# A change to a kernel

A Trainium2 kernel in raw Bass. Each change is traced through the code before it is run; then its result is given, and at the end why.

## The inputs

The reference program's inputs, by name, type and shape:

~~~text
x: float32 [16, 256, 512]
ctx_1024: float32 [16, 256, 512]
g_xattn: float32 [1]
g_ffn: float32 [1]
L0_xattn_igate_w: float32 [8, 1536]
L0_xattn_igate_b: float32 [8]
L0_xattn_fgate_w: float32 [8, 1536]
L0_xattn_fgate_b: float32 [8]
L0_xattn_ln_scale: float32 [512]
L0_ffn_router_w: float32 [16, 512]
L0_ffn_expert_gate: float32 [16, 512, 256]
L0_ffn_expert_up: float32 [16, 512, 256]
L0_ffn_expert_down: float32 [16, 256, 512]
L0_ffn_shared_gate: float32 [512, 512]
L0_ffn_shared_up: float32 [512, 512]
L0_ffn_shared_down: float32 [512, 512]
~~~

## The kernel

This version passes the check below. Parts that the changes do not touch are left out, as marked.

~~~python
from contextlib import ExitStack
# ... lines 2 to 7 stand in the diff
ALU = mybir.AluOpType
ACT = mybir.ActivationFunctionType
AX_X = mybir.AxisListType.X
P = 128
B, S, D = 16, 256, 512
# ... lines 13 to 18 stand in the diff
ST = S // P
NT = T // P
DC = D // P
IC = I // P
SC = IS // P
# ... lines 24 to 27 left out
CAP = T + P
# ... lines 29 to 35 stand in the diff
class Event:
    def __init__(self, sem, per=1, start=0):
        self.sem, self.per, self.start = sem, per, start
    def upto(self, n, k=None):
        value = n * self.per + (self.per if k is None else k)
        if isinstance(value, int) and value <= 0:
            return 0
        return value + self.start
class Item:
    def __init__(self, i, offset):
        self.i, self.offset = i, offset
        self.n = i * 2 + offset
        self.half = i + offset // 2
        self.par = offset % 2
    def __add__(self, k):
        return Item(self.i, self.offset + k)
def flamingo_kernel(nc, x, ctx_in, g_xattn, g_ffn, igate_w, igate_b, fgate_w, fgate_b, ln_scale,
# ... lines 53 to 56 left out
    out_tok = out.rearrange("b s d -> (b s) d")
    routed_x = nc.dram_tensor("routed_x", (DUMP + P, D), F32).ap()
    routed_y = nc.dram_tensor("routed_y", (TILES * P, D), F32).ap()
    with ExitStack() as stack:
        def sb(name, shape, dt=F32):
            return stack.enter_context(nc.sbuf_tensor(name, shape, dt))
        def event(name, per=1, start=0):
            return Event(stack.enter_context(nc.semaphore(name)), per, start)
        bank = [stack.enter_context(nc.psum_tensor(f"bank{n}", [P, 512], F32)) for n in range(8)]
        TP, SM, MB, QK, HO, FF = bank[0], bank[1], bank[2:4], bank[4:6], bank[6], bank[7]
# ... lines 67 to 69 left out
        one = sb("one", [P, 1])
# ... lines 71 to 75 left out
        expert_row = sb("expert_row", [P, E])
# ... lines 77 to 99 stand in the diff
        ln_var = sb("ln_var", [P, ST])
# ... lines 101 to 107 left out
        max_mid = sb("max_mid", [NH, S], BF16)
        max_rest = sb("max_rest", [NH, S])
# ... lines 110 to 122 stand in the diff
        h_rstd = sb("h_rstd", [P, ST])
# ... lines 124 to 126 left out
        x2_rstd = sb("x2_rstd", [P, ST])
# ... lines 128 to 134 stand in the diff
        top_at = sb("top_at", [P, ST, TOPK])
        one_hot = sb("one_hot", [P, ST, TOPK, E])
# ... lines 137 to 145 left out
        place_pick = sb("place_pick", [P, ST * TOPK, E])
# ... lines 147 to 155 stand in the diff
        count = sb("count", [P, E])
# ... lines 157 to 167 left out
        y_slot_f = sb("y_slot_f", [P, B * ST * TOPK])
        y_slot = sb("y_slot", [P, B * ST * TOPK], U32)
# ... lines 170 to 183 stand in the diff
        stood = event("stood")
        act_const = event("act_const")
        wT_made = event("wT_made")
        wT_copied = event("wT_copied")
# ... lines 188 to 211 left out
        qk_made = event("qk_made", NH)
# ... lines 213 to 215 left out
        pv_made = event("pv_made", NH)
# ... lines 217 to 219 left out
        x2_made = event("x2_made", ST)
# ... lines 221 to 226 stand in the diff
        gap_made = event("gap_made")
# ... lines 228 to 239 left out
        sh_act_made = event("sh_act_made", SC)
        sh_down_made = event("sh_down_made", ST)
# ... lines 242 to 245 left out
        tables_made = event("tables_made")
# ... lines 247 to 257 stand in the diff
        act_made = event("act_made")
        act_turned = event("act_turned")
        actT_made = event("actT_made")
        y_made = event("y_made", start=1)
# ... lines 262 to 266 left out
        fin_made = event("fin_made")
        out_stored = [event(f"out_stored{k}", 16) for k in range(4)]
        N_SMALL = 8
        N_SHARED = 3
        def apart(eng):
            eng.sem_inc(stood.sem, 1)
        block = stack.enter_context(nc.Block())
        @block.sync
        def _(sp):
            def load_x(b):
                sp.dma_start(base_out[:, bass.ds(b.n * ST, ST), :],
                             x_tok[bass.ds(b.n, 1)].rearrange("a p j d -> (a p) j d")).then_inc(x_in[b.par].sem, 16)
            def load_ctx(b):
                sp.dma_start(cs_in[:, b.par, :, :], c_tok[bass.ds(b.n, 1)].rearrange("a p j d -> (a p) j d")
                             ).then_inc(c_in[b.par].sem, 16)
# ... lines 282 to 287 stand in the diff
                    sp.wait_ge(ctxT_made.sem, ctxT_made.upto(b.n - 2))
                    apart(sp)
                    sp.wait_ge(v_made.sem, v_made.upto(b.n - 2))
                    apart(sp)
                    load_ctx(b)
                    sp.wait_ge(x_in[b.par].sem, x_in[b.par].upto(b.half - 1))
                    apart(sp)
                    load_x(b)
            def load_tile(n, k):
                row = sp.value_load(row_tab[0:1, bass.ds(n, 1)], min_val=0, max_val=DUMP)
                sp.dma_start(xt[:, k, :], routed_x[bass.ds(row, P), :]).then_inc(xt_in[k].sem, 16)
            sp.wait_ge(pads_made.sem, pads_made.upto(0))
            with sp.Fori(0, E) as e:
                row = sp.value_load(pad_tab[0:1, bass.ds(e, 1)], min_val=0, max_val=DUMP - P)
                sp.dma_start(routed_x[bass.ds(row, P), :], zeros[:, :]).then_inc(padded.sem, 16)
            sp.dma_start(routed_x[DUMP:DUMP + P, :], zeros[:, :]).then_inc(padded.sem, 16)
            sp.wait_ge(tables_made.sem, tables_made.upto(0))
            for par in range(2):
                sp.wait_ge(scattered[par].sem, scattered[par].upto(B // 2 - 1))
            sp.wait_ge(padded.sem, padded.upto(E))
            for n in range(XRING - 1):
                load_tile(n, n)
            def store_tile(t, par):
                sp.wait_ge(y_copied.sem, y_copied.upto(t))
                apart(sp)
                sp.dma_start(routed_y[bass.ds(t * P, P), :], y_out[:, par, :]).then_inc(y_stored[par].sem, 16)
            def turn(n, k, ahead=True):
                if ahead:
                    sp.wait_ge(xt_turned.sem, xt_turned.upto(n - 1))
                    apart(sp)
                    load_tile(n + XRING - 1, (k + XRING - 1) % XRING)
                store_tile(n, k % 2)
# ... lines 320 to 326 left out
            for n in range(TILES - XRING, TILES):
                turn(n, n % XRING, n + XRING - 1 < TILES)
            with sp.Fori(0, NT // 4) as i:
# ... lines 330 to 336 stand in the diff
        def _(pool):
# ... lines 338 to 372 left out
                         allow_small_or_imprecise_dtypes=True))
# ... lines 374 to 388 stand in the diff
                apart(pool)
                g.tensor_copy(v_aug[:, b.par, :, :, 0:DH],
                              cs_in[:, b.par, :, :].rearrange("p j (h d) -> p j h d", h=NH)
                              ).then_inc(v_made.sem, 1)
            def scatter(b):
                pool.wait_ge(slots_made.sem, slots_made.upto(b.n))
                apart(pool)
                for j in range(ST):
                    for k in range(TOPK):
                        c = j * TOPK + k
                        pool.indirect_dma_start(
                            out=routed_x, in_=x2n[:, b.par, j, :], in_offset=None,
                            out_offset=bass.IndirectOffsetOnAxis(ap=slot_u[:, b.par, c:c + 1], axis=0),
                        ).then_inc(scattered[b.par].sem, 16)
            def rstd(b, made, var, to, told):
                pool.wait_ge(made.sem, made.upto(b.n))
                g.tensor_tensor(to[:, :], var[:, :], minus_half[:, :], ALU.pow).then_inc(told.sem, 1)
            def stats(b):
                rstd(b, ln_var_made, ln_var, ln_rstd, ln_rstd_made)
            def h_stats(b):
# ... lines 409 to 418 stand in the diff
                if rest and route:
# ... lines 420 to 425 stand in the diff
            step(Item(0, 0), route=False, rest=False)
            step(Item(0, 1), rest=False)
# ... lines 428 to 430 left out
                step(Item(i, 4))
# ... lines 432 to 454 stand in the diff
                pool.wait_ge(y_at_made.sem, y_at_made.upto(n))
# ... lines 456 to 462 stand in the diff
                gather(k, k)
            with pool.Fori(1, NT // 4) as i:
                for k in range(4):
                    pool.wait_ge(fin_made.sem, fin_made.upto(i * 4 + k - 4))
                    gather(i * 4 + k, k)
        @block.scalar
        def _(act):
# ... lines 470 to 478 left out
            ]
# ... lines 480 to 486 stand in the diff
            def turn_out(j, to):
                return s.copy(to[:, :, j * P:(j + 1) * P], TP[:, :].rearrange("p (c t) -> p c t", c=DC))
            def turn_ctx(b, j):
                act.wait_ge(ctx_turned.sem, ctx_turned.upto(b.n, j + 1))
                act.wait_ge(qk_made.sem, qk_made.upto(b.n - 2))
                turn_out(j, ctxT[:, b.par]).then_inc(ctxT_made.sem, 1)
            def turn_x(b, j):
                act.wait_ge(xn_turned.sem, xn_turned.upto(b.n, j + 1))
                turn_out(j, xnT[:, b.par]).then_inc(xnT_made.sem, 1)
# ... lines 496 to 502 stand in the diff
                act.wait_ge(f_exp_made.sem, f_exp_made.upto(b.n))
# ... lines 504 to 521 left out
            def shared(b, m):
# ... lines 523 to 544 stand in the diff
                    turn_x(F, 0)
# ... lines 546 to 563 left out
                if route:
                    shared(G, 0)
# ... lines 566 to 575 stand in the diff
            with act.Fori(0, (B - 4) // 2) as i:
                step(Item(i, 3))
                step(Item(i, 4))
# ... lines 579 to 587 stand in the diff
                             ).then_inc(act_tanh_made.sem, 1)
            def copy_y(t):
                act.wait_ge(y_made.sem, y_made.upto(t.n))
                act.wait_ge(y_stored[t.par].sem, y_stored[t.par].upto(t.half - 1))
                s.copy(y_out[:, t.par, :], bank[5 + t.par][:, :]).then_inc(y_copied.sem, 1)
            def expert_step(t, ahead2=True, ahead1=True):
                if ahead2:
                    copy_x(t + 2)
                if ahead1:
                    tanh_gate(t + 1)
                copy_y(t)
# ... lines 599 to 609 left out
        def _(pe):
            mm, tr = nc.tensor.matmul, nc.tensor.transpose
            pe.wait_ge(pool_const.sem, POOL_CONSTS)
            pe.wait_ge(small_in.sem, small_in.upto(N_SMALL - 1))
            for c in range(3 * DC):
                tr(SM[:, c * 16:(c + 1) * 16], gate_rows[:, c * P:(c + 1) * P], ident[0:2 * NH, 0:2 * NH])
            for c in range(DC):
# ... lines 617 to 630 stand in the diff
                    pe.wait_ge(xnT_made.sem, xnT_made.upto(B - 1))
                turn_tile(x2n[:, b.par, j, :]).then_inc(x2_turned.sem, 1)
            def turn_ctx(b, j):
# ... lines 634 to 640 stand in the diff
                pe.wait_ge(ctxT_made.sem, ctxT_made.upto(b.n))
                pe.wait_ge(xnT_made.sem, xnT_made.upto(b.n, j))
                turn_tile(xn[:, j, :]).then_inc(xn_turned.sem, 1)
            def gates_pe(b):
# ... lines 645 to 647 left out
                for c in range(2 * DC):
                    src = (xnT if c < DC else ctxT)[:, b.par, c % DC, :]
                    last = mm(SM[0:FG + NH, 0:S], gate_wT[:, c, :], src, start=(c == 0), stop=(c == 2 * DC - 1))
                last.then_inc(gates_made.sem, 1)
            def columns(b, route):
# ... lines 653 to 658 left out
                for j in range(ST):
                    last = tr(row_columns[:, j, :], key_max[:, j * P:(j + 1) * P], ident[0:FG + NH, 0:FG + NH])
                last.then_inc(columns_turned.sem, 1)
            def head(b, h):
# ... lines 663 to 674 left out
                for at, n in ((0, S), (S, P)):
                    mm(MB[k][:, at:at + n], head_sel[0:96, h, :], max_parts[0:96, b.par, S - n:S],
                       start=True, stop=False)
                    last = mm(MB[k][:, at:at + P], identb[:, :], mask_b[:, :], start=False, stop=True)
                last.then_inc(max_spread.sem, 1)
            def pv(b, h):
# ... lines 681 to 689 left out
                mm(HO[:, r + VW:r + 2 * VW], cmat[:, k, S:TRI], v_aug[:, b.par, 1, h, :],
                   start=False, stop=True).then_inc(pv_made.sem, 1)
            def rank(b, front, attend):
# ... lines 693 to 698 left out
                mm(SM[:, 0:E], ones_b[:, :], taken[:, b.par, :], start=False, stop=True)
                mm(SM[:, E:2 * E], before_b[:, :], chosen[:, 1, :], start=True, stop=False)
# ... lines 701 to 708 stand in the diff
                    pe.wait_ge(base_made.sem, base_made.upto(b.n - 1))
                if m == 0:
                    pe.wait_ge(place_step.sem, place_step.upto(b.n - 1, 1))
                    if front:
# ... lines 713 to 723 stand in the diff
            def shared_down(b, j):
                pe.wait_ge(sh_act_made.sem, sh_act_made.upto(b.n))
# ... lines 726 to 733 stand in the diff
                pe.wait_ge(place_step.sem, place_step.upto(B - 1, 1))
                mm(SM[:, 0:E], ones_b[:, :], taken[:, B % 2, :], start=True, stop=True).then_inc(counts_made.sem, 1)
            def step(t, front=True, attend=True, route=True, rest=True):
                F, A, G, H = t + 1, t, t + -1, t + -2
# ... lines 738 to 807 left out
            tr(SM[0:1, 0:P], tile_info[:, 2:3], ident[:, :])
            tr(SM[0:1, P:2 * P], tile_info[:, 3:4], ident[:, :]).then_inc(tables_turned.sem, 1)
# ... lines 810 to 816 stand in the diff
            def expert_of(t):
# ... lines 818 to 829 stand in the diff
                pe.wait_ge(actT_made.sem, actT_made.upto(t.n - 1))
                for c in range(IC):
                    last = tr(bank[4][:, c * P:(c + 1) * P], act_a[:, t.par, c * P:(c + 1) * P], ident[:, :])
                last.then_inc(act_turned.sem, 1)
            def down(t):
                slot = pe.snap(expert_of(t) % RING)
# ... lines 836 to 844 stand in the diff
                    e = expert_of(t + 1)
                    slot = pe.snap(e % RING)
                if ahead2:
                    turn_rows(lap * 16 + 16, t + 2, k)
                turn_act(t)
                if ahead1:
                    gate_up(t + 1, e, slot)
                down(t)
            pe.sem_inc(y_made.sem, y_made.start)
# ... lines 854 to 866 left out
        def _(dve):
            v = nc.vector
            pe_w = SM[:, 0:(3 * DC + DC) * 16].rearrange("p (c n) -> p c n", n=16)
            dve.wait_ge(wT_made.sem, 1)
# ... lines 871 to 878 stand in the diff
                                ).then_inc(wT_copied.sem, 1)
# ... lines 880 to 886 stand in the diff
# ... lines 887 to 898 left out
            def norm_front(b):
                dve.wait_ge(ln_rstd_made.sem, ln_rstd_made.upto(b.n))
                dve.wait_ge(xn_turned.sem, xn_turned.upto(b.n - 1))
                for j in range(ST):
                    v.tensor_scalar(xn[:, j, :], base_tile(b, j), ln_mv[:, j, 0:1], ln_rstd[:, j:j + 1],
                                    ALU.subtract, ALU.mult).then_inc(xn_made.sem, 1)
# ... lines 905 to 1016 left out
            def top(b):
# ... lines 1018 to 1051 left out
                v.tensor_scalar(all_w[:, bass.ds(b.n, 1), :].rearrange("p a n -> p (a n)"),
                                top_w[:, :, :].rearrange("p j k -> p (j k)"), tanh_g[:, 1:2], None,
                                ALU.mult).then_inc(route_kept.sem, 1)
# ... lines 1055 to 1057 left out
            def rank(b):
# ... lines 1059 to 1067 left out
                v.tensor_reduce(slot_f[:, :], place_pick[:, :, :], AX_X, ALU.add).then_inc(place_step.sem, 1)
# ... lines 1069 to 1071 left out
                v.tensor_copy(all_slot[:, bass.ds(b.n, 1), :].rearrange("p a n -> p (a n)"), slot_f[:, :]
# ... lines 1073 to 1085 stand in the diff
                                       ALU.mult, ALU.add
# ... lines 1087 to 1098 left out
            def step(t, front=True, attend=True, route=True, rest=True):
                F, A, G, H = t + 1, t, t + -1, t + -2
# ... lines 1101 to 1132 left out
                if rest:
                    shared_down(H, 1)
                if front:
# ... lines 1136 to 1142 stand in the diff
                    out_pair(A, 2)
# ... lines 1144 to 1160 left out
                if attend:
                    out_pair(A, 3)
# ... lines 1163 to 1168 stand in the diff
                step(Item(i, 3))
# ... lines 1170 to 1188 left out
            assert steps[0] == TABLE_STEPS
            v.tensor_copy(first_tab[:, :], tile_first[0:1, :])
# ... lines 1191 to 1196 stand in the diff
                v.scalar_tensor_tensor(act_g[:, t.par, :], act_t[:, t.par, :], 1.0,
                                       bank[2 + t.par][:, 0:I], ALU.add, ALU.mult
# ... lines 1199 to 1202 left out
                                       ).then_inc(act_made.sem, 1)
# ... lines 1204 to 1214 stand in the diff
            then(v.tensor_scalar(shift[:, :], tile_first[:, :], float(P), None, ALU.mult))
# ... lines 1216 to 1222 left out
            then(v.tensor_copy(y_slot[:, :], y_slot_f[:, :]))
# ... lines 1224 to 1244 stand in the diff
            for k in range(4):
# ... lines 1246 to 1277 left out
~~~

## The check

Each version is built for the chip and then run in the instruction-level simulator with its race detector on. The run must end, and the outputs must be finite and agree with the reference within bounds. A version can fail by a data race, a semaphore race, a deadlock, NaN or inf, wrong values, a read of memory that it has not written, or a refusal by the build. The simulator fills memory that was never written with NaN and refuses most reads of bytes that still belong to an earlier tile.

## Change 1, to the kernel above

~~~diff
--- before.py
+++ after.py
@@ -2,6 +2,7 @@
 import concourse.bass as bass
 from concourse import mybir
 F32 = mybir.dt.float32
+F32R = mybir.dt.float32r
 BF16 = mybir.dt.bfloat16
 I32 = mybir.dt.int32
 U32 = mybir.dt.uint32
@@ -13,6 +14,7 @@
 NH, DH = 8, 64
 E, I = 16, 256
 IS = 512
+PARTS = ((0, 0), (0, 1), (1, 0))
 FG = 32
 TOPK = 2
 T = B * S
@@ -29,7 +31,7 @@
 DUMP = E * CAP
 TILES = (T * TOPK + E * (P - 1)) // P
 TILES += TILES % 2
-RING = 4
+RING = 2
 XRING = 4
 TRI = S + P
 VW = DH + 1
@@ -77,23 +79,24 @@
         part_no = sb("part_no", [P, 1])
         minus_half = sb("minus_half", [P, ST])
         gate_wT = sb("gate_wT", [P, 2 * DC, FG + NH])
-        router_wT = sb("router_wT", [P, DC, E])
+        router_wT = sb("router_wT", [P, 2, DC, E], F32R)
         gate_bias = sb("gate_bias", [P, 1])
         ln_row = sb("ln_row", [P, D])
         g_col = sb("g_col", [P, 2])
         tanh_g = sb("tanh_g", [P, 2])
         EW = DC * 2 * I + IC * D
-        w_ring = sb("w_ring", [P, RING, EW])
-        w_gu = w_ring[:, :, 0:DC * 2 * I].rearrange("p r (c i) -> p r c i", c=DC)
-        w_dn = w_ring[:, :, DC * 2 * I:EW].rearrange("p r (c d) -> p r c d", c=IC)
-        sh_w = w_ring[:, 2:4, :].rearrange("p r n -> p (r n)").rearrange("p (w c i) -> p w c i", w=3, c=DC)
-        sh_gate, sh_up, sh_down = (sh_w[:, k] for k in range(3))
-        last_w = w_ring[:, 0:2, :].rearrange("p r n -> p (r n)")
-        xt = sb("xt", [P, XRING, D])
+        w_ring = sb("w_ring", [P, RING, 2, EW], F32R)
+        w_gu = w_ring[:, :, :, 0:DC * 2 * I].rearrange("p r h (c i) -> p r h c i", c=DC)
+        w_dn = w_ring[:, :, :, DC * 2 * I:EW].rearrange("p r h (c d) -> p r h c d", c=IC)
+        sh_flat = w_ring[:, :, :, :].rearrange("p r h n -> p r (h n)")
+        sh_w = sh_flat.rearrange("p r (w c i) -> p r w c i", w=3, c=DC)
+        sh_gate, sh_up, sh_down = (sh_w[:, :, k] for k in range(3))
+        area = [sb("area0", [P, EW]), sb("area1", [P, 2 * ST * NH * VW + 4 * TRI])]
+        assert 2 * ST * NH * VW + 4 * TRI >= EW and 2 * DC * S + ST * D == EW
         cs_in = sb("cs_in", [P, 2, ST, D])
-        v_aug = sb("v_aug", [P, 2, ST, NH, VW])
+        v_aug = area[1][:, 0:2 * ST * NH * VW].rearrange("p (a j h w) -> p a j h w", a=2, j=ST, h=NH)
         xn = sb("xn", [P, ST, D])
-        xnT = sb("xnT", [P, 2, DC, S])
+        xnT = area[0][:, 0:2 * DC * S].rearrange("p (a c s) -> p a c s", a=2, c=DC)
         ctxT = sb("ctxT", [P, 2, DC, S])
         ln_stat = sb("ln_stat", [P, ST, 6])
         ln_mv = sb("ln_mv", [P, ST, 2])
@@ -110,13 +113,13 @@
         max_parts = sb("max_parts", [P, 2, S], BF16)
         max_log = sb("max_log", [P, ST, NH])
         norm_floor = sb("norm_floor", [P, 2, ST, NH])
-        decay = sb("decay", [P, 2, TRI])
-        cmat = sb("cmat", [P, 2, TRI])
+        scores = area[1][:, 2 * ST * NH * VW:].rearrange("p (a n) -> p a n", a=4)
+        decay, cmat = scores[:, 0:2], scores[:, 2:4]
         norm = sb("norm", [P, 2, ST])
         norm_abs = sb("norm_abs", [P, 2, ST])
         norm_e = sb("norm_e", [P, 2, ST])
         norm_inv = sb("norm_inv", [P, 2, ST])
-        heads = sb("heads", [P, ST, D])
+        heads = area[0][:, 2 * DC * S:EW].rearrange("p (j d) -> p j d", j=ST)
         h_stat = sb("h_stat", [P, ST, 6])
         h_mv = sb("h_mv", [P, ST, 2])
         h_var = sb("h_var", [P, ST])
@@ -128,7 +131,7 @@
         x2n = sb("x2n", [P, 2, ST, D])
         rows = x2n[0:E].rearrange("p a j d -> p (a j) d")
         gate_rows, router_rows = rows[:, 0:3, :].rearrange("p a d -> p (a d)"), rows[:, 3, :]
-        x2nT = sb("x2nT", [P, DC, S])
+        x2nT = sb("x2nT", [P, 2, DC, S], F32R)
         logits = sb("logits", [P, ST, E])
         top8 = sb("top8", [P, ST, 8])
         top8_at = sb("top8_at", [P, ST, 8], U32)
@@ -147,9 +150,10 @@
         slot_f = sb("slot_f", [P, ST * TOPK])
         slot_u = sb("slot_u", [P, 2, ST * TOPK], U32)
         silu_t = sb("silu_t", [P, S])
-        silu_g = sb("silu_g", [P, S])
-        sh_actT = sb("sh_actT", [P, SC, S])
+        sh_act = sb("sh_act", [P, 2, S])
+        sh_actT = sb("sh_actT", [P, 2, SC, S], F32R)
         base_out = sb("base_out", [P, NT, D])
+        sh_in = base_out[:, NT - 3 * DC * D // D:NT, :].rearrange("p a d -> p (a d)")
         all_hot = sb("all_hot", [P, B, ST * TOPK, E], BF16)
         all_slot = sb("all_slot", [P, B, ST * TOPK])
         all_w = sb("all_w", [P, B, ST * TOPK])
@@ -170,14 +174,18 @@
         first_tab = sb("first_tab", [1, E], I32)
         row_tab = sb("row_tab", [1, P], I32)
         expert_tab = sb("expert_tab", [1, P], I32)
-        xtT = xnT[:, :, 0:2, :].rearrange("p a c s -> p a (c s)")
-        act_t, act_g, act_a, act_aT = (ctxT[:, :, k, :] for k in range(4))
+        xt = x2n[:, :, :, :].rearrange("p a j d -> p (a j) d")
+        xtT = x2nT[:, :, :, :].rearrange("p h c s -> p h (c s)").rearrange("p h (a n) -> p h a n", a=2)
+        act_t, act_g, act_a = (ctxT[:, :, k, :] for k in range(3))
+        act_aT = sh_actT[:, :, 0:2, :]
+        stage = [area[k][:, 0:EW] for k in range(2)]
         y_out = cs_in[:, 0]
         hot_shift = cs_in[:, 1].rearrange("p j (n e) -> p (j n) e", e=E)
         zeros = xn[:, 0, :]
         y_at = sb("y_at", [P, 4, TOPK], U32)
-        y_in = last_w[:, 0:4 * TOPK * D].rearrange("p (n k d) -> p n k d", n=4, k=TOPK)
-        fin = last_w[:, 4 * TOPK * D:4 * (TOPK + 1) * D].rearrange("p (n d) -> p n d", n=4)
+        y_in = [area[k // 2][:, k % 2 * TOPK * D:(k % 2 + 1) * TOPK * D].rearrange("p (k d) -> p k d", k=TOPK)
+                for k in range(4)]
+        fin = [area[k // 2][:, (4 + k % 2) * D:(5 + k % 2) * D] for k in range(4)]
         small_in = event("small_in", 16)
         weights_in = event("weights_in", 16)
         pool_const = event("pool_const")
@@ -221,6 +229,11 @@
         x2n_made = event("x2n_made", ST)
         x2_turned = event("x2_turned", ST)
         x2nT_made = event("x2nT_made", ST)
+        x2lo_made = event("x2lo_made", ST)
+        sh_hi_made = event("sh_hi_made", SC)
+        sh_lo_made = event("sh_lo_made", SC)
+        shared_hi_in = event("shared_hi_in")
+        shared_in = event("shared_in")
         router_made = event("router_made")
         logits_made = event("logits_made")
         top_step = event("top_step", 2 * ST + 1)
@@ -247,11 +260,15 @@
         pads_made = event("pads_made")
         padded = event("padded", 16)
         y_slots_made = event("y_slots_made")
-        expert_dma = event("expert_dma", 48)
+        expert_dma = [event(f"expert_dma{k}", 48) for k in range(2)]
+        expert_hi_in = event("expert_hi_in")
+        expert0_hi_in = event("expert0_hi_in")
         expert_in = event("expert_in")
         xt_in = [event(f"xt_in{k}", 16) for k in range(XRING)]
         xt_turned = event("xt_turned")
         xtT_made = event("xtT_made")
+        xt_lo_made = event("xt_lo_made")
+        aT_hi_made = event("aT_hi_made")
         gu_made = event("gu_made")
         act_tanh_made = event("act_tanh_made")
         act_silu_made = event("act_silu_made")
@@ -282,6 +299,7 @@
             for n in range(2):
                 load_x(Item(0, n))
                 load_ctx(Item(0, n))
+            sp.wait_ge(shared_in.sem, shared_in.upto(0))
             with sp.Fori(0, (B - 2) // 2) as i:
                 for u in range(2):
                     b = Item(i, 2 + u)
@@ -330,7 +348,7 @@
                 for k in range(4):
                     n = i * 4 + k
                     sp.wait_ge(fin_made.sem, fin_made.upto(n))
-                    sp.dma_start(out_tok[bass.ds(n * P, P), :], fin[:, k, :]).then_inc(out_stored[k].sem, 16)
+                    sp.dma_start(out_tok[bass.ds(n * P, P), :], fin[k]).then_inc(out_stored[k].sem, 16)
             for k in range(4):
                 sp.wait_ge(out_stored[k].sem, out_stored[k].upto(NT // 4 - 1))
         @block.gpsimd
@@ -374,15 +392,12 @@
             assert made[0] == POOL_CONSTS
             settle()
             def load_expert(e, k):
-                sides = (
-                    (w_gu[:, k, :, 0:I], expert_gate, DC), (w_gu[:, k, :, I:2 * I], expert_up, DC),
-                    (w_dn[:, k, :, :], expert_down, IC),
-                )
+                gu = stage[k][:, 0:DC * 2 * I].rearrange("p (c i) -> p c i", c=DC)
+                dn = stage[k][:, DC * 2 * I:EW].rearrange("p (c d) -> p c d", c=IC)
+                sides = ((gu[:, :, 0:I], expert_gate, DC), (gu[:, :, I:2 * I], expert_up, DC), (dn, expert_down, IC))
                 for to, of, c in sides:
                     src = of[bass.ds(e, 1)].rearrange("a (c p) i -> (a p) c i", p=P)
-                    pool.dma_start(to, src).then_inc(expert_dma.sem, 16)
-            for e in range(RING - 2):
-                load_expert(e, e)
+                    pool.dma_start(to, src).then_inc(expert_dma[k].sem, 16)
             def values(b):
                 pool.wait_ge(c_in[b.par].sem, c_in[b.par].upto(b.half))
                 pool.wait_ge(pv_made.sem, pv_made.upto(b.n - 2))
@@ -409,10 +424,21 @@
                 rstd(b, h_var_made, h_var, h_rstd, h_rstd_made)
             def x2_stats(b):
                 rstd(b, x2_var_made, x2_var, x2_rstd, x2_rstd_made)
+            def keep(b, m):
+                pool.wait_ge(sh_hi_made.sem, sh_hi_made.upto(b.n, m + 1))
+                apart(pool)
+                g.tensor_tensor(sh_actT[:, 1, m, :], sh_act[:, m % 2, :], sh_actT[:, 0, m, :], ALU.subtract
+                                ).then_inc(sh_lo_made.sem, 1)
             def step(t, front=True, attend=True, route=True, rest=True):
                 F, A, G, H = t + 1, t, t + -1, t + -2
+                if rest:
+                    keep(H, 1)
+                    keep(H, 2)
                 if front:
                     stats(F)
+                if rest:
+                    keep(H, 3)
+                if front:
                     values(F)
                 if route:
                     x2_stats(G)
@@ -420,6 +446,8 @@
                     scatter(H)
                 if route and not attend:
                     scatter(G)
+                if route:
+                    keep(G, 0)
                 if attend:
                     h_stats(A)
             step(Item(0, -1), attend=False, route=False, rest=False)
@@ -432,23 +460,41 @@
             step(Item(0, B - 1), front=False)
             step(Item(0, B), front=False, attend=False)
             step(Item(0, B + 1), front=False, attend=False, route=False)
-            pool.wait_ge(expert_dma.sem, expert_dma.upto(RING - 3))
-            pool.sem_inc(expert_in.sem, RING - 2)
+            pool.wait_ge(qk_made.sem, qk_made.upto(B - 1))
+            pool.wait_ge(pv_made.sem, pv_made.upto(B - 1))
+            pool.wait_ge(x2_made.sem, x2_made.upto(B - 1))
+            for e in range(RING):
+                load_expert(e, e)
             pool.wait_ge(sh_down_made.sem, sh_down_made.upto(B - 1))
-            for e in range(RING - 2, RING):
-                load_expert(e, e)
-            pool.wait_ge(expert_dma.sem, expert_dma.upto(RING - 1))
-            pool.sem_inc(expert_in.sem, 2)
+            pool.wait_ge(expert_dma[1].sem, expert_dma[1].upto(0))
+            g.tensor_tensor(w_ring[:, 1, 0, :], stage[1], one[:, :].to_broadcast([P, EW]), ALU.mult).then_inc(expert_hi_in.sem, 1)
+            pool.wait_ge(expert_hi_in.sem, expert_hi_in.upto(0))
+            pool.wait_ge(expert_in.sem, expert_in.upto(0))
+            g.tensor_tensor(w_ring[:, 1, 1, :], stage[1], w_ring[:, 1, 0, :], ALU.subtract
+                            ).then_inc(expert_in.sem, 1)
+            load_expert(2, 0)
+            pool.wait_ge(expert_in.sem, expert_in.upto(1))
+            load_expert(3, 1)
             pool.wait_ge(tables_made.sem, tables_made.upto(0))
-            with pool.Fori(0, (E - RING) // RING) as i:
-                for k in range(RING):
-                    e = i * RING + RING + k
-                    used = pool.value_load(first_tab[0:1, bass.ds(e - (RING - 1), 1)],
-                                           min_val=0, max_val=TILES)
-                    pool.wait_ge(y_made.sem, used + y_made.start)
-                    load_expert(e, k)
-                    pool.wait_ge(expert_dma.sem, expert_dma.upto(e))
-                    pool.sem_inc(expert_in.sem, 1)
+            def split_expert(e, k, lap):
+                used = pool.value_load(first_tab[0:1, bass.ds(e - 1, 1)], min_val=0, max_val=TILES)
+                pool.wait_ge(y_made.sem, used + y_made.start)
+                apart(pool)
+                pool.wait_ge(expert_dma[k].sem, expert_dma[k].upto(lap))
+                apart(pool)
+                g.tensor_tensor(w_ring[:, k, 0, :], stage[k], one[:, :].to_broadcast([P, EW]), ALU.mult).then_inc(expert_hi_in.sem, 1)
+                pool.wait_ge(expert_hi_in.sem, expert_hi_in.upto(e - 1))
+                apart(pool)
+                g.tensor_tensor(w_ring[:, k, 1, :], stage[k], w_ring[:, k, 0, :], ALU.subtract
+                                ).then_inc(expert_in.sem, 1)
+            with pool.Fori(1, E // 2 - 1) as lap:
+                for k in range(2):
+                    split_expert(lap * 2 + k, k, lap)
+                    pool.wait_ge(expert_in.sem, expert_in.upto(lap * 2 + k))
+                    apart(pool)
+                    load_expert(lap * 2 + k + 2, k)
+            for k in range(2):
+                split_expert(E - 2 + k, k, E // 2 - 1)
             for par in range(2):
                 pool.wait_ge(y_stored[par].sem, y_stored[par].upto(TILES // 2 - 1))
             def gather(n, k):
@@ -456,7 +502,7 @@
                 apart(pool)
                 for c in range(TOPK):
                     pool.indirect_dma_start(
-                        out=y_in[:, k, c, :], in_=routed_y, out_offset=None,
+                        out=y_in[k][:, c, :], in_=routed_y, out_offset=None,
                         in_offset=bass.IndirectOffsetOnAxis(ap=y_at[:, k, c:c + 1], axis=0),
                     ).then_inc(y_got[k].sem, 16)
             for k in range(4):
@@ -480,7 +526,8 @@
             assert len(small) == N_SMALL
             for to, of in small:
                 act.dma_start(to, of).then_inc(small_in.sem, 16)
-            for to, of in ((sh_gate, shared_gate), (sh_up, shared_up), (sh_down, shared_down)):
+            for k, of in enumerate((shared_gate, shared_up, shared_down)):
+                to = sh_in[:, k * DC * D:(k + 1) * DC * D].rearrange("p (c i) -> p c i", c=DC)
                 act.dma_start(to, of.rearrange("(c p) i -> p c i", p=P)).then_inc(weights_in.sem, 16)
             act.wait_ge(small_in.sem, small_in.upto(N_SMALL - 1))
             s.activation(tanh_g[:, :], g_col[:, :], ACT.Tanh).then_inc(act_const.sem, 1)
@@ -496,7 +543,7 @@
             def turn(b, j):
                 act.wait_ge(x2_turned.sem, x2_turned.upto(b.n, j + 1))
                 act.wait_ge(sh_made.sem, sh_made.upto(b.n - 1))
-                turn_out(j, x2nT[:]).then_inc(x2nT_made.sem, 1)
+                turn_out(j, x2nT[:, 0]).then_inc(x2nT_made.sem, 1)
             def log_gates(b):
                 act.wait_ge(f_abs_made.sem, f_abs_made.upto(b.n))
                 s.activation(f_row[FG:, :], f_row[FG:, :], ACT.Exp, scale=-1.0).then_inc(f_exp_made.sem, 1)
@@ -523,22 +570,33 @@
                 act.wait_ge(sh_made.sem, sh_made.upto(b.n, m + 1))
                 act.wait_ge(sh_silu_made.sem, sh_silu_made.upto(b.n, m))
                 s.activation(silu_t[:, :], FF[:, 0:S], ACT.Tanh, scale=0.5).then_inc(sh_tanh_made.sem, 1)
+            def keep(b, m):
+                act.wait_ge(sh_act_made.sem, sh_act_made.upto(b.n, m + 1))
+                act.wait_ge(sh_down_made.sem, sh_down_made.upto(b.n - 1))
+                s.copy(sh_actT[:, 0, m, :], sh_act[:, m % 2, :]).then_inc(sh_hi_made.sem, 1)
+            def split_shared():
+                act.wait_ge(weights_in.sem, weights_in.upto(N_SHARED - 1))
+                s.copy(sh_flat[:, 0, :], sh_in).then_inc(shared_hi_in.sem, 1)
             def step(t, front=True, attend=True, route=True, rest=True):
                 F, A, G, H = t + 1, t, t + -1, t + -2
                 if attend:
                     head(A, 0)
                 if rest:
+                    keep(H, 1)
                     shared(H, 2)
                 if attend:
                     head(A, 1)
                 if front:
                     turn_ctx(F, 0)
                 if rest:
+                    keep(H, 2)
                     shared(H, 3)
                 if attend:
                     head(A, 2)
                 if front:
                     turn_ctx(F, 1)
+                if rest:
+                    keep(H, 3)
                 if attend:
                     head(A, 3)
                 if front:
@@ -566,10 +624,12 @@
                 if attend:
                     head(A, 7)
                 if route:
+                    keep(G, 0)
                     shared(G, 1)
                 if front:
                     columns(F)
             step(Item(0, -1), attend=False, route=False, rest=False)
+            split_shared()
             step(Item(0, 0), route=False, rest=False)
             step(Item(0, 1), rest=False)
             step(Item(0, 2))
@@ -579,9 +639,12 @@
             step(Item(0, B - 1), front=False)
             step(Item(0, B), front=False, attend=False)
             step(Item(0, B + 1), front=False, attend=False, route=False)
+            act.wait_ge(expert_dma[0].sem, expert_dma[0].upto(0))
+            act.wait_ge(sh_down_made.sem, sh_down_made.upto(B - 1))
+            s.copy(w_ring[:, 0, 0, :], stage[0]).then_inc(expert0_hi_in.sem, 1)
             def copy_x(t):
                 act.wait_ge(xt_turned.sem, xt_turned.upto(t.n))
-                s.copy(xtT[:, t.par, :], bank[t.par][:, :]).then_inc(xtT_made.sem, 1)
+                s.copy(xtT[:, 0, t.par, :], bank[t.par][:, :]).then_inc(xtT_made.sem, 1)
             def tanh_gate(t):
                 act.wait_ge(gu_made.sem, gu_made.upto(t.n))
                 s.activation(act_t[:, t.par, :], bank[2 + t.par][:, 0:I], ACT.Tanh, scale=0.5
@@ -617,14 +680,14 @@
                 last = tr(SM[:, (3 * DC + c) * 16:(3 * DC + c + 1) * 16],
                           router_rows[:, c * P:(c + 1) * P], ident[0:E, 0:E])
             last.then_inc(wT_made.sem, 1)
-            pe.wait_ge(wT_copied.sem, 5)
+            pe.wait_ge(wT_copied.sem, 6)
             def turn_tile(src):
                 for c in range(DC):
                     last = tr(TP[:, c * P:(c + 1) * P], src[:, c * P:(c + 1) * P], ident[:, :])
                 return last
             def turn(b, j, front):
                 pe.wait_ge(x2n_made.sem, x2n_made.upto(b.n, j + 1))
-                pe.wait_ge(x2nT_made.sem, x2nT_made.upto(b.n, j))
+                pe.wait_ge(x2lo_made.sem, x2lo_made.upto(b.n, j))
                 if front:
                     pe.wait_ge(xnT_made.sem, xnT_made.upto(b.n + 2))
                 else:
@@ -634,7 +697,7 @@
                 pe.wait_ge(c_in[b.par].sem, c_in[b.par].upto(b.half))
                 pe.wait_ge(ctxT_made.sem, ctxT_made.upto(b.n, j))
                 pe.wait_ge(xnT_made.sem, xnT_made.upto(b.n - 1))
-                pe.wait_ge(x2nT_made.sem, x2nT_made.upto(b.n - 3))
+                pe.wait_ge(x2lo_made.sem, x2lo_made.upto(b.n - 3))
                 turn_tile(cs_in[:, b.par, j, :]).then_inc(ctx_turned.sem, 1)
             def turn_x(b, j):
                 pe.wait_ge(xn_made.sem, xn_made.upto(b.n, j + 1))
@@ -701,8 +764,8 @@
                 mm(SM[:, E:2 * E], ones_b[:, :], taken_mid[:, :], start=False, stop=True
                    ).then_inc(ranks_made.sem, 1)
             def shared(b, m, front):
-                pe.wait_ge(weights_in.sem, weights_in.upto(N_SHARED - 1))
-                pe.wait_ge(x2nT_made.sem, x2nT_made.upto(b.n))
+                pe.wait_ge(shared_in.sem, shared_in.upto(0))
+                pe.wait_ge(x2lo_made.sem, x2lo_made.upto(b.n))
                 if m:
                     pe.wait_ge(sh_act_made.sem, sh_act_made.upto(b.n, m))
                 else:
@@ -713,11 +776,13 @@
                         pe.wait_ge(gates_read.sem, gates_read.upto(b.n + 2))
                 for n, (at, w) in enumerate(((0, sh_gate), (S, sh_up))):
                     for c in range(DC):
-                        last = mm(FF[:, at:at + S], w[:, c, m * P:(m + 1) * P], x2nT[:, c, :],
-                                  start=(c == 0), stop=(c == DC - 1))
-                        if m == 0:
-                            logit = mm(SM[:, n * E:(n + 1) * E], x2nT[:, c, n * P:(n + 1) * P],
-                                       router_wT[:, c, :], start=(c == 0), stop=(c == DC - 1))
+                        for p, (w_part, x_part) in enumerate(PARTS):
+                            last = mm(FF[:, at:at + S], w[:, w_part, c, m * P:(m + 1) * P], x2nT[:, x_part, c, :],
+                                      start=(c + p == 0), stop=(c == DC - 1 and p == 2))
+                            if m == 0:
+                                logit = mm(SM[:, n * E:(n + 1) * E], x2nT[:, x_part, c, n * P:(n + 1) * P],
+                                           router_wT[:, w_part, c, :],
+                                           start=(c + p == 0), stop=(c == DC - 1 and p == 2))
                     if m == 0 and n == 1:
                         logit.then_inc(router_made.sem, 1)
                 last.then_inc(sh_made.sem, 1)
@@ -726,8 +791,10 @@
                 if j:
                     pe.wait_ge(base_made.sem, base_made.upto(b.n, j))
                 for m in range(SC):
-                    last = mm(FF[:, :], sh_actT[:, m, j * P:(j + 1) * P], sh_down[:, m, :],
-                              start=(m == 0), stop=(m == SC - 1))
+                    pe.wait_ge(sh_lo_made.sem, sh_lo_made.upto(b.n, m + 1))
+                    for p, (w_part, x_part) in enumerate(PARTS):
+                        last = mm(FF[:, :], sh_actT[:, x_part, m, j * P:(j + 1) * P], sh_down[:, w_part, m, :],
+                                  start=(m + p == 0), stop=(m == SC - 1 and p == 2))
                 last.then_inc(sh_down_made.sem, 1)
             def count_rows(b):
                 pe.wait_ge(chosen_made.sem, chosen_made.upto(B - 1))
@@ -810,7 +877,7 @@
             step(Item(0, B + 1), front=False, attend=False, route=False)
             def turn_rows(n, t, k):
                 pe.wait_ge(xt_in[k].sem, n)
-                pe.wait_ge(xtT_made.sem, xtT_made.upto(t.n - 2))
+                pe.wait_ge(xt_lo_made.sem, xt_lo_made.upto(t.n - 2))
                 for c in range(DC):
                     last = tr(bank[t.par][:, c * P:(c + 1) * P], xt[:, k, c * P:(c + 1) * P], ident[:, :])
                 last.then_inc(xt_turned.sem, 1)
@@ -818,12 +885,13 @@
                 return pe.value_load(expert_tab[0:1, bass.ds(t.n, 1)], min_val=0, max_val=E - 1)
             def gate_up(t, e, slot):
                 pe.wait_ge(expert_in.sem, e + 1)
-                pe.wait_ge(xtT_made.sem, xtT_made.upto(t.n))
+                pe.wait_ge(xt_lo_made.sem, xt_lo_made.upto(t.n))
                 pe.wait_ge(act_made.sem, act_made.upto(t.n - 2))
                 for c in range(DC):
-                    last = mm(bank[2 + t.par][:, :], xtT[:, t.par, c * P:(c + 1) * P],
-                              w_gu[:, bass.ds(slot, 1), c, :].rearrange("p a i -> p (a i)"),
-                              start=(c == 0), stop=(c == DC - 1))
+                    for p, (w_part, x_part) in enumerate(PARTS):
+                        last = mm(bank[2 + t.par][:, :], xtT[:, x_part, t.par, c * P:(c + 1) * P],
+                                  w_gu[:, bass.ds(slot, 1), w_part, c, :].rearrange("p a i -> p (a i)"),
+                                  start=(c + p == 0), stop=(c == DC - 1 and p == 2))
                 last.then_inc(gu_made.sem, 1)
             def turn_act(t):
                 pe.wait_ge(act_made.sem, act_made.upto(t.n))
@@ -836,9 +904,10 @@
                 pe.wait_ge(actT_made.sem, actT_made.upto(t.n))
                 pe.wait_ge(y_copied.sem, y_copied.upto(t.n - 2))
                 for c in range(IC):
-                    last = mm(bank[5 + t.par][:, :], act_aT[:, t.par, c * P:(c + 1) * P],
-                              w_dn[:, bass.ds(slot, 1), c, :].rearrange("p a i -> p (a i)"),
-                              start=(c == 0), stop=(c == IC - 1))
+                    for p, (w_part, x_part) in enumerate(PARTS):
+                        last = mm(bank[5 + t.par][:, :], act_aT[:, x_part, t.par, c * P:(c + 1) * P],
+                                  w_dn[:, bass.ds(slot, 1), w_part, c, :].rearrange("p a i -> p (a i)"),
+                                  start=(c + p == 0), stop=(c == IC - 1 and p == 2))
                 last.then_inc(y_made.sem, 1)
             def expert_step(t, k, lap, ahead2=True, ahead1=True):
                 if ahead1:
@@ -871,8 +940,10 @@
             for k in range(2):
                 v.tensor_copy(gate_wT[:, :, k * FG:k * FG + NH], pe_w[:, 0:2 * DC, k * NH:(k + 1) * NH]
                               ).then_inc(wT_copied.sem, 1)
-            v.tensor_copy(router_wT[:, :, :], pe_w[:, 3 * DC:4 * DC, :]).then_inc(wT_copied.sem, 1)
+            v.tensor_copy(router_wT[:, 0], pe_w[:, 3 * DC:4 * DC, :]).then_inc(wT_copied.sem, 1)
             dve.wait_ge(wT_copied.sem, 3)
+            v.tensor_tensor(router_wT[:, 1], pe_w[:, 3 * DC:4 * DC, :], router_wT[:, 0], ALU.subtract
+                            ).then_inc(wT_copied.sem, 1)
             for k in range(2):
                 both = gate_wT[:, DC:2 * DC, k * FG:k * FG + NH]
                 v.tensor_tensor(both, pe_w[:, 2 * DC:3 * DC, k * NH:(k + 1) * NH], both, ALU.add
@@ -880,7 +951,7 @@
             dve.wait_ge(act_const.sem, 1)
             v.tensor_scalar(ln_row[:, :], ln_row[:, :], tanh_g[:, 0:1], None, ALU.mult
                             ).then_inc(wT_copied.sem, 1)
-            dve.wait_ge(wT_copied.sem, 6)
+            dve.wait_ge(wT_copied.sem, 7)
             dve.wait_ge(pool_const.sem, POOL_CONSTS)
             def base_tile(b, j):
                 return base_out[:, bass.ds(b.n * ST + j, 1), :].rearrange("p a d -> p (a d)")
@@ -1073,13 +1144,21 @@
                               ).then_inc(route_kept.sem, 1)
             def shared(b, m):
                 dve.wait_ge(sh_tanh_made.sem, sh_tanh_made.upto(b.n, m + 1))
-                dve.wait_ge(sh_act_made.sem, sh_act_made.upto(b.n, m))
-                v.scalar_tensor_tensor(silu_g[:, :], silu_t[:, :], 1.0, FF[:, 0:S], ALU.add, ALU.mult
+                dve.wait_ge(sh_lo_made.sem, sh_lo_made.upto(b.n, m - 1))
+                v.scalar_tensor_tensor(sh_act[:, m % 2, :], silu_t[:, :], 1.0, FF[:, 0:S], ALU.add, ALU.mult
                                        ).then_inc(sh_silu_made.sem, 1)
                 dve.wait_ge(sh_silu_made.sem, sh_silu_made.upto(b.n, m + 1))
-                dve.wait_ge(sh_down_made.sem, sh_down_made.upto(b.n - 1))
-                v.scalar_tensor_tensor(sh_actT[:, m, :], silu_g[:, :], 0.5, FF[:, S:2 * S], ALU.mult, ALU.mult
-                                ).then_inc(sh_act_made.sem, 1)
+                v.scalar_tensor_tensor(sh_act[:, m % 2, :], sh_act[:, m % 2, :], 0.5, FF[:, S:2 * S],
+                                       ALU.mult, ALU.mult).then_inc(sh_act_made.sem, 1)
+            def turn(b, j):
+                dve.wait_ge(x2nT_made.sem, x2nT_made.upto(b.n, j + 1))
+                own = x2nT[:, :, :, j * P:(j + 1) * P]
+                v.tensor_tensor(own[:, 1], TP[:, :].rearrange("p (c t) -> p c t", c=DC), own[:, 0], ALU.subtract
+                                ).then_inc(x2lo_made.sem, 1)
+            def split_shared():
+                dve.wait_ge(shared_hi_in.sem, shared_hi_in.upto(0))
+                v.tensor_tensor(sh_flat[:, 1, :], sh_in, sh_flat[:, 0, :], ALU.subtract
+                                ).then_inc(shared_in.sem, 1)
             def shared_down(b, j):
                 dve.wait_ge(sh_down_made.sem, sh_down_made.upto(b.n, j + 1))
                 v.scalar_tensor_tensor(base_tile(b, j), FF[:, :], tanh_g[:, 1:2], base_tile(b, j),
@@ -1136,7 +1215,12 @@
                     gates_dve(F)
                 if attend:
                     head(A, 5)
+                if route:
+                    turn(G, 0)
+                if attend:
                     head(A, 6)
+                if route:
+                    turn(G, 1)
                 if rest and route:
                     rank(H)
                 if attend:
@@ -1163,6 +1247,7 @@
                     h_stats(A)
             step(Item(0, -1), attend=False, route=False, rest=False)
             step(Item(0, 0), route=False, rest=False)
+            split_shared()
             step(Item(0, 1), rest=False)
             step(Item(0, 2))
             with dve.Fori(0, (B - 4) // 2) as i:
@@ -1191,6 +1276,9 @@
             dve.wait_ge(tables_turned.sem, tables_turned.upto(0))
             v.tensor_copy(row_tab[:, :], SM[0:1, 0:P])
             v.tensor_copy(expert_tab[:, :], SM[0:1, P:2 * P]).then_inc(tables_made.sem, 1)
+            dve.wait_ge(expert0_hi_in.sem, expert0_hi_in.upto(0))
+            v.tensor_tensor(w_ring[:, 0, 1, :], stage[0], w_ring[:, 0, 0, :], ALU.subtract
+                            ).then_inc(expert_in.sem, 1)
             step(Item(0, B + 1), front=False, attend=False, route=False)
             def silu(t):
                 dve.wait_ge(act_tanh_made.sem, act_tanh_made.upto(t.n))
@@ -1204,11 +1292,22 @@
             def copy_actT(t):
                 dve.wait_ge(act_turned.sem, act_turned.upto(t.n))
                 dve.wait_ge(y_made.sem, y_made.upto(t.n - 2))
-                v.tensor_copy(act_aT[:, t.par, :], bank[4][:, 0:I]).then_inc(actT_made.sem, 1)
-            def expert_step(t, ahead1=True):
+                v.tensor_copy(act_aT[:, 0, t.par, :], bank[4][:, 0:I]).then_inc(aT_hi_made.sem, 1)
+                dve.wait_ge(aT_hi_made.sem, aT_hi_made.upto(t.n))
+                v.tensor_tensor(act_aT[:, 1, t.par, :], bank[4][:, 0:I], act_aT[:, 0, t.par, :], ALU.subtract
+                                ).then_inc(actT_made.sem, 1)
+            def rest_x(t):
+                dve.wait_ge(xtT_made.sem, xtT_made.upto(t.n))
+                v.tensor_tensor(xtT[:, 1, t.par, :], bank[t.par][:, :], xtT[:, 0, t.par, :], ALU.subtract
+                                ).then_inc(xt_lo_made.sem, 1)
+            def expert_step(t, ahead2=True, ahead1=True):
                 copy_actT(t)
+                if ahead2:
+                    rest_x(t + 2)
                 if ahead1:
                     silu(t + 1)
+            rest_x(Item(0, 0))
+            rest_x(Item(0, 1))
             silu(Item(0, 0))
             expert_step(Item(0, 0))
             expert_step(Item(0, 1))
@@ -1224,21 +1323,21 @@
             with dve.Fori(0, (TILES - 4) // 2) as i:
                 expert_step(Item(i, 2))
                 expert_step(Item(i, 3))
-            expert_step(Item(0, TILES - 2))
-            expert_step(Item(0, TILES - 1), ahead1=False)
+            expert_step(Item(0, TILES - 2), ahead2=False)
+            expert_step(Item(0, TILES - 1), ahead2=False, ahead1=False)
             def place_rows(n, k):
                 v.tensor_copy(y_at[:, k, :], y_slot[:, bass.ds(n * TOPK, TOPK)]).then_inc(y_at_made.sem, 1)
             weights = all_w[:, :, :].rearrange("p b n -> p (b n)")
             def combine(lap, k, more=True):
                 n = lap * 4 + k
                 dve.wait_ge(y_got[k].sem, y_got[k].upto(lap))
-                v.scalar_tensor_tensor(y_in[:, k, 0, :], y_in[:, k, 0, :], weights[:, bass.ds(n * TOPK, 1)],
+                v.scalar_tensor_tensor(y_in[k][:, 0, :], y_in[k][:, 0, :], weights[:, bass.ds(n * TOPK, 1)],
                                        base_out[:, bass.ds(n, 1), :].rearrange("p a d -> p (a d)"),
                                        ALU.mult, ALU.add).then_inc(fin_step.sem, 1)
                 dve.wait_ge(fin_step.sem, fin_step.upto(n))
                 dve.wait_ge(out_stored[k].sem, out_stored[k].upto(lap - 1))
-                v.scalar_tensor_tensor(fin[:, k, :], y_in[:, k, 1, :], weights[:, bass.ds(n * TOPK + 1, 1)],
-                                       y_in[:, k, 0, :], ALU.mult, ALU.add).then_inc(fin_made.sem, 1)
+                v.scalar_tensor_tensor(fin[k], y_in[k][:, 1, :], weights[:, bass.ds(n * TOPK + 1, 1)],
+                                       y_in[k][:, 0, :], ALU.mult, ALU.add).then_inc(fin_made.sem, 1)
                 if more:
                     place_rows(n + 4, k)
             dve.wait_ge(table_step.sem, table_step.upto(steps[0] - 1))
~~~

### Trace

1. Hunks in order.
 - Constants: `PARTS` of three pairs, `RING` 4 to 2, dtype `F32R`.
 - Buffers: `router_wT`, `x2nT`, `sh_actT` and `w_ring` gain a hi/lo axis. `area0`/`area1` hold `xnT`, `heads`, `v_aug`, `decay`, `cmat` and later `stage`, `y_in`, `fin`. `sh_in` lies over the tail of `base_out`, `xt` over `x2n`, `xtT` over `x2nT`, `act_aT` over `sh_actT`.
 - Events: `x2lo_made`, `sh_hi_made`, `sh_lo_made`, `shared_hi_in`, `shared_in`, two `expert_dma`, `expert_hi_in`, `expert0_hi_in`, `xt_lo_made`, `aT_hi_made`.
 - SP: waits on `shared_in`; stores `fin[k]`.
 - Pool: `load_expert` into `stage`, `keep`, `split_expert`, indexed `gather`.
 - ACT: `sh_in` loads, `keep`, `split_shared`, hi copy of expert 0, hi `copy_x`.
 - PE: three-part matmuls for shared, router, gate/up and down; waits moved to the lo events.
 - DVE: router lo, `turn`, `split_shared`, expert 0 lo, `rest_x`, two-part `copy_actT`.

2. Do the shapes agree? EW = 4*512 + 2*512 = 3072. `sh_flat` has 2*3072 = 6144 per r, and w*c*i = 3*4*512 = 6144. `sh_in` is 12 tiles of 512 = 6144. `area1` is 2*2*8*65 + 1536 = 2080 + 1536 = 3616, at least 3072. `area0` is 2048 + 1024 = 3072. `y_in` plus `fin` per area: 2*1024 + 2*512 = 3072. All fit. Growth in bytes: minus 8192 (`xt`), plus 256 + 4096 + 1024 + 4096, so 1280 more; the total cannot be formed.

3. Are the accumulation flags right? `start=(c + p == 0)` holds only at c = 0, p = 0; stop only at the last c with p = 2. In FF the group at column 0 closes before the one at S opens, and the SM groups for n = 0 and 1 do the same. The Trainium skill says a `first_mm` clears the bits of the whole bank, which hurts only a group still open; none is. The pairs give hi*hi, hi*lo and lo*hi.

4. Is `sh_in` overwritten by x loads? It covers tiles 20 to 31, which are batches 10 to 15. SP loads batches 0 and 1, then `sp.wait_ge(shared_in.sem, shared_in.upto(0))`. DVE raises that in `split_shared()` after `step(Item(0, 0), ...)`, whose F is 1 and whose A is 0, both loaded. ACT made the hi part after `step(Item(0, -1), ...)`. PE's first `shared` comes with G = 0 at t = 1, and DVE has split by then. This start neither loops nor races.

5. Is the two-deep `sh_act` ring safe? DVE `shared(b, m)` waits `sh_lo_made.upto(b.n, m - 1)`. For n = 1, m = 0 the value is 3, meaning lo of (0, 2) is done, the last user of buffer 0. For m = 1 it is 4, covering (0, 3) in buffer 1. ACT `keep` waits `sh_down_made.upto(b.n - 1)` before writing `sh_actT` hi, and Pool follows `sh_hi_made`. PE waits `sh_lo_made` per m. The data is ordered.

6. TP and `x2nT`: DVE `turn` waits `x2nT_made.upto(b.n, j + 1)` and reads TP after ACT has. PE reuses TP only past `x2lo_made`, for both j in `turn` and for b.n - 3 in `turn_ctx`. ACT's write of `x2nT` hi waits for all of `sh_made` of b - 1, and DVE's lo write follows it. Ordered.

7. Expert loads into `stage`: Pool waits `qk_made`, `pv_made` and `x2_made` of B - 1. `xnT`, `v_aug` and `cmat` are then spent; the read of `heads` behind `x2_made` is in lines left out. After that, `load_expert(2, 0)` follows `expert_in` at 1, raised by DVE once it has read `stage[0]`; `load_expert(3, 1)` follows `expert_in` at 2. Two engines raise `expert_in`, but Pool waits for 1 before its own increment, so the order is fixed.

8. Who frees slot 0 for expert 0, and can every party get there? `w_ring` slot 0 holds the hi shared weights, so ACT, after `step(Item(0, B + 1), ...)`, waits `sh_down_made.upto(B - 1)` and then does `s.copy(w_ring[:, 0, 0, :], stage[0]).then_inc(expert0_hi_in.sem, 1)`. The wait needs B*ST = 32.

 DVE, after `tables_made`, does
 `dve.wait_ge(expert0_hi_in.sem, expert0_hi_in.upto(0))`
 and the lo subtraction. Only on the line after that does it call `step(Item(0, B + 1), front=False, attend=False, route=False)`.

9. What does that DVE step hold? H = t - 2 = B - 1 = 15, with `rest` true. Its printed body has `if rest: shared_down(H, 1)`. No earlier call has H = 15: the one before it is t = B, H = 14.

 Now follow `sh_down_made` from 30 to 32. It comes only from PE `shared_down(b, j)`. For j = 1 PE waits `base_made.upto(15, 1)` = 31. DVE's `shared_down` rewrites `base_tile(b, j)`; the line carrying its increment is left out, but the name and PE's wait point to that function. `shared_down(15, 0)` needs H = 15, so it belongs to DVE's `step(Item(0, B + 1))`.

10. Can the loop be escaped by another route to 32? Test the path through the activations. PE's `shared_down` also waits `sh_lo_made.upto(15, m + 1)` up to 64. Pool's `keep(H, 3)` waits `sh_hi_made`, ACT's `keep(H, 3)` waits `sh_act_made.upto(15, 4)` = 64, and DVE `shared` raises that. ACT runs `shared(H, 2)` and `shared(H, 3)` under `rest`. The DVE positions for m = 2 and 3 are left out, yet ACT's printed order suggests the same step. Even if they stood earlier, the `base_made` path remains.

 The cycle: DVE waits for `expert0_hi_in`; ACT waits for `sh_down_made` at 32 (or sooner for `sh_act_made`); PE waits for DVE's work on batch 15; DVE has not issued it, since its queue is in order and stands at the wait. No schedule avoids this. Pool stands too, in its own `keep` or at `sh_down_made.upto(B - 1)`.

11. Remaining places, briefly. `xt` over `x2n`: SP loads after `scattered` and `tables_made`, so the scatters have read it. `rest_x` reads the bank after ACT's copy, and PE's rewrite waits `xt_lo_made`. `copy_actT` reads bank 4 twice, and PE's `turn_act` waits `actT_made` after both. `split_expert` waits `first_tab` of e - 1, meaning all tiles of expert e - 2 are through `down`. Operands are legal as printed: GpSimd touches SBUF only, and each DVE instruction takes one PSUM input. The wait count for `wT_copied`, 6 to 7 on DVE and 5 to 6 on PE, matches the one new increment.

12. Weighing: the only fault found is the wait placed ahead of DVE's last shared step, and it holds on every schedule. A refusal for space or an `F32R` rule would come first but nothing printed shows one. The forecast is that the run goes through the batches and stops near batch 15, with DVE at `expert0_hi_in`, ACT short of its hi copy, and PE and Pool behind them.

Verdict before the run: it deadlocks (chance of passing: 5 in 100).

### Result

The version deadlocked.

~~~text
DeadlockException: Deadlock detected!
simulate(): machine quiescent with 41 timeline(s) still parked — deadlock:
  core 0 I-1716: parked on SemWait { wait: SyncWait { sync_type: semaphore, id: 167, ant_name: Some("sh_act_made"), wait_mode: sem_ge_imm, wait_value: Some(63), wait_reg: None }, receive_overhead_ns: 4 }
  core 0 I-214: parked on SemWait { wait: SyncWait { sync_type: semaphore, id: 197, ant_name: Some("y_copied"), wait_mode: sem_ge_imm, wait_value: Some(1), wait_reg: None }, receive_overhead_ns: 0 }
  core 0 I-4111: parked on SemWait { wait: SyncWait { sync_type: semaphore, id: 167, ant_name: Some("sh_act_made"), wait_mode: sem_ge_imm, wait_value: Some(63), wait_reg: None }, receive_overhead_ns: 29 }
~~~

## Trying a fix

Steps 8 to 10 found this fault. The parked `sh_act_made` value 63 is `upto(15, 3)`, which step 10's activation path needs; `y_copied` at 1 fits SP's first store, further downstream. The message is cut at three of 41 timelines.

~~~diff
--- before.py
+++ after.py
@@ -1277,8 +1277,8 @@
             v.tensor_copy(row_tab[:, :], SM[0:1, 0:P])
             v.tensor_copy(expert_tab[:, :], SM[0:1, P:2 * P]).then_inc(tables_made.sem, 1)
+            step(Item(0, B + 1), front=False, attend=False, route=False)
             dve.wait_ge(expert0_hi_in.sem, expert0_hi_in.upto(0))
             v.tensor_tensor(w_ring[:, 0, 1, :], stage[0], w_ring[:, 0, 0, :], ALU.subtract
                             ).then_inc(expert_in.sem, 1)
-            step(Item(0, B + 1), front=False, attend=False, route=False)
             def silu(t):
                 dve.wait_ge(act_tanh_made.sem, act_tanh_made.upto(t.n))
~~~

DVE now issues its work on batch 15 before it waits for `expert0_hi_in`, so `sh_down_made` can reach 32 and ACT can make the hi copy. DVE still raises `expert_in` to 1 ahead of `rest_x`, and Pool and PE wait for that. No count or buffer changes. The risk is a second fault in the expert phase, which has not yet run: the two-slot ring, the reuse of `stage` by `y_in`, or the numeric bounds. Passing is likely. Chance of passing: 85 in 100.

The patched version passed the check.

The run confirms that the block is gone and that the reused buffers and the bounds hold in this check; the patched version was not run on a chip. The patch cures the fault: every wait stays.

## Why change 1 failed

An in-order queue cannot reach work that stands behind a wait whose raiser needs that work. The rule comes from the code's semaphores; the Trainium skill, on the VectorE queue, calls it strict FIFO, and its hang guide lists unsatisfiable semaphore waits. Before the change, DVE made its last `step` call with no such wait in front of it. A chip would hang too (not run).

The trace in hindsight. The forecast was right. Steps 8 and 9 decided it: the wait on `expert0_hi_in` stands ahead of DVE's only call with H = 15.

The block closes sooner than the `sh_down_made` path that steps 8 and 9 follow: at `sh_act_made` 63, which step 10 allows for with "(or sooner for `sh_act_made`)". The result supports step 10's guess that DVE does m = 2 in the same step, on left-out lines. The 31 for `base_made` rests on an undisplayed event declaration, and step 6 on the left-out order of PE.

Step 11 holds a false statement: "each DVE instruction takes one PSUM input". `split_shared` and expert 0's subtraction take none; at most one is the true count. The patched version's pass settles the remaining doubts for the simulator only.

To carry over. When a wait is added to an in-order engine queue ahead of existing work, check whether its raiser needs that work first, directly or through other engines, above all in the last pipeline step where the stages drain.
